# Four-layer attention and mixture-of-experts stack over four sequences

A Trainium2 kernel in Tile, and a series of changes to it. Each change is traced through the code, then its result is given.

The kernel takes four sequences of 512 tokens through attention and feed-forward layers, of which layers 1 and 3 send each token to two of eight experts. Each stage is a Python generator, and `Streams.run` always advances the ready generator with the lowest priority number, so its modelled times and its counters such as `bulk`, `acc` and `moe` settle only the order in which instructions are coded. The framework orders the engines by the tiles that they read and write. The `wp` pool holds work tiles with a slot count per tag from `BUFS`, else from the call's `bufs` or two, and PSUM is split into five `psA` and three `psB` tiles of one bank each. `expert_tiles` gathers rows and expert weights by indirect DMA, runs the two products of each 128-row tile one step apart, and stores the results in DRAM, from where `combine` gathers them back.

## The inputs

The reference program's inputs, by name, type and shape:

~~~text
L0_attn_x: float32 [4, 512, 128]
L0_attn_norm1_w: float32 [128]
L0_attn_norm2_w: float32 [128]
L0_attn_in_proj_w: float32 [640, 128]
L0_attn_out_proj_w: float32 [128, 128]
L0_attn_fc_w: float32 [512, 128]
L0_attn_proj_w: float32 [128, 512]
L0_ffn_w_up: float32 [512, 128]
L0_ffn_w_down: float32 [128, 512]
L1_attn_q_heads: float32 [128, 128]
L1_attn_k_heads: float32 [128, 128]
L1_attn_v_heads: float32 [128, 128]
L1_attn_output_proj: float32 [128, 128]
L1_ffn_router_w: float32 [128, 8]
L1_ffn_w1: float32 [8, 128, 512]
L1_ffn_b1: float32 [8, 512]
L1_ffn_w2: float32 [8, 512, 128]
L1_ffn_b2: float32 [8, 128]
L1_ffn_sw1: float32 [128, 512]
L1_ffn_sb1: float32 [512]
L1_ffn_sw2: float32 [512, 128]
L1_ffn_sb2: float32 [128]
L2_attn_W_qkv: float32 [128, 384]
L2_attn_b_qkv: float32 [384]
L2_attn_W_proj: float32 [128, 128]
L2_attn_b_proj: float32 [128]
L2_ffn_Win: float32 [128, 64]
L2_ffn_bin_: float32 [64]
L2_ffn_W1: float32 [64, 16]
L2_ffn_b1: float32 [64, 16]
L2_ffn_W2: float32 [64, 16]
L2_ffn_b2: float32 [64]
L2_ffn_Wout: float32 [64, 128]
L2_ffn_bout: float32 [128]
L3_attn_w_qkv: float32 [128, 384]
L3_attn_w_out: float32 [128, 128]
L3_attn_b_out: float32 [128]
L3_attn_void_q: float32 [1, 16, 1, 8]
L3_attn_void_k: float32 [1, 16, 1, 8]
L3_attn_void_v: float32 [1, 16, 1, 8]
L3_attn_attention_trace: float32 [16, 1, 1]
L3_attn_temperature_factor: float32 [16, 1, 1]
L3_ffn_ln_gamma: float32 [128]
L3_ffn_ln_beta: float32 [128]
L3_ffn_router_w: float32 [8, 128]
L3_ffn_gate_up_w: float32 [8, 512, 128]
L3_ffn_down_w: float32 [8, 128, 256]
~~~

## The kernel

This version passes the check below. Parts that the changes do not touch are left out, as marked.

~~~python
import math
from collections import deque
from contextlib import ExitStack
import numpy as np
import concourse.bass as bass
import concourse.tile as tile
from concourse import mybir
from concourse.masks import make_identity
from concourse._compat import with_exitstack
F32 = mybir.dt.float32
F32R = mybir.dt.float32r
BF16 = mybir.dt.bfloat16
I32 = mybir.dt.int32
AF = mybir.ActivationFunctionType
ALU = mybir.AluOpType
AX = mybir.AxisListType
P = 128
NB = 4
S = 512
NT = 4
H = 16
DK = 8
NE = 8
CAP = 640
NS = CAP // P
RES = float(1.0 / np.sqrt(2.0))
LN_EPS = 1e-5
F32EPS = float(np.finfo(np.float32).eps)
NEG = -1.0e30
_STAGES = 8
def _slopes(n):
    start = 2 ** (-(2 ** (-(math.log2(n) - 3))))
    return [start * start**i for i in range(n)]
SLOPES = _slopes(H)
SMALL = (
# ... lines 36 to 38 left out
CF = 860
CS = 220
CT = 430
LAT = 150
class Streams:
    def __init__(self):
        self.now = 0.0
        self.free = {"V": 0.0, "A": 0.0, "G": 0.0}
        self.live = []
        self.done = set()
        self.sem = {}
    def emit(self, pe, *chain, after=0.0):
        t = max(self.now, after)
        if pe:
            self.now = t = t + pe
        for e, ns in chain:
            t = self.free[e] = max(self.free[e], t + LAT) + ns
        return t + LAT
    def add(self, prio, gen, key=None):
        self.live.append([prio, len(self.live), gen, key, 0.0])
    def ready(self, w):
        if w is None:
            return True
        if isinstance(w, (int, float)):
            return w <= self.now
        if isinstance(w, tuple) and w[0] == "sem":
            return self.sem.get(w[1], 0) > 0
        return w in self.done
    def run(self):
        while self.live:
            c = [s for s in self.live if self.ready(s[4])]
            if not c:
                ts = [s[4] for s in self.live if isinstance(s[4], (int, float))]
                assert ts, [(s[3], s[4]) for s in self.live]
                self.now = min(ts)
                continue
            s = min(c, key=lambda v: (v[0], v[1]))
            try:
                s[4] = next(s[2])
            except StopIteration:
                self.live.remove(s)
                self.done.add(s[3])
    def acquire(self, name):
        yield ("sem", name)
        self.sem[name] -= 1
    def release(self, name):
        self.sem[name] += 1
@with_exitstack
def seq_kernel(ctx: ExitStack, tc: tile.TileContext, A: dict, out: bass.AP):
    nc = tc.nc
    ctx.enter_context(nc.allow_low_precision(reason="float32r operands are exact splits"))
    cp = ctx.enter_context(tc.tile_pool(name="cp", bufs=1))
    wp = ctx.enter_context(tc.tile_pool(name="wp", bufs=2))
    ps = ctx.enter_context(tc.tile_pool(name="ps", bufs=4, space=bass.MemoryType.PSUM))
    dp = ctx.enter_context(tc.tile_pool(name="dp", bufs=1, space=bass.MemoryType.DRAM))
    def const(shape, name, dt=F32):
        return cp.tile(shape, dt, tag=name, name=name)
    BUFS = dict(
        xt=5, xT=2, mT=1, oT=1, hT=2, xs=2, x1=2, hc=4, pt=4, t0=2, t1=2, t2=2, t3=2, t4=2, t5=2, t6=2,
        p0=1, p1=1, sq_scr=1, ph2=1, ph8=1, win=1, av=2, ot=2, wq=2, num=1,
        zk=3, me_x=3, me_w=3, me_t=3, me_y=2, yg=3, oh_lo=1, oh_hi=1, oh_rhs=1, row1=1,
    )
    SAME = dict(
        ta="t0", pre="t1", kt="t2", vs="t3", qs="t4", q2="t5", tg="t6", rqx="t5",
        hi="p0", lo="p1", s2="t4", rows_f="t6",
        t_pos="t0", raw="me_w", tern="me_w", bout="sq_scr",
    )
    for i_ in range(8):
        SAME[f"f2h{i_}"] = ("t0", "t1", "t2", "t3", "t5", "t6", "x1", "hT")[i_]
    for i_ in range(4):
        SAME[f"gsq{i_}"] = f"t{i_}"
    ALT, alt = {}, [None]
    def work(shape, tag, dt=F32, bufs=None):
        tag = SAME.get(tag, tag)
        if alt[0] is not None and tag in ALT:
            v = ALT[tag].popleft()
            ALT[tag].append(v)
            n = int(np.prod(shape[1:]))
            v = v[:, :n]
            return v if len(shape) == 2 else v.rearrange("p (a b) -> p a b", a=shape[1]) if len(shape) == 3 else v.rearrange("p (a b c) -> p a b c", a=shape[1], b=shape[2])
        return wp.tile(shape, dt, tag=tag, name=tag, bufs=BUFS.get(tag, bufs or 2))
    def psA():
        return ps.tile([P, 512], F32, tag="A", name="psA", bufs=5)
    def psB():
        return ps.tile([P, 512], F32, tag="B", name="psB", bufs=3)
    S_ = Streams()
    emit = S_.emit
    V, SC, G, T = nc.vector, nc.scalar, nc.gpsimd, nc.tensor
    def wload(layer):
        t = work([P, 4, P], "wq")
        nc.sync.dma_start(t, A[layer + "_w"].rearrange("p (i d) -> p i d", i=4))
        return {k: t[:, i, :] for i, k in enumerate("qkvo")}
    X = {}
# ... lines 132 to 134 left out
    small = const([P, A["small"].shape[1]], "small")
    for b in range(NB):
        X[b] = work([P, NT, P], "xt")
        nc.sync.dma_start(X[b], A["x"][b].rearrange("(t p) d -> p t d", p=P))
        if b == 0:
            nc.scalar.dma_start(w_in, A["l0_w"][:, :640])
# ... lines 141 to 158 left out
    AW = {"c": l1w}
# ... lines 160 to 180 left out
    QS = [const([P, 4, 512], f"QS{i}", F32R) for i in range(2)]
    KS = const([P, 4, 512], "KS", F32R)
    VW = H * 9 + 24
    VA = [const([P, NT, VW], f"VA{i}") for i in range(2)]
    ZK, zc = [], [0]
    def zk_new():
        z = work([P, 4, 512], "zk", dt=F32R)
        G.memset(z.bitcast(F32), 0.0)
        ZK.append(z)
        emit(0, ("G", 1900))
# ... lines 191 to 211 left out
    ALT["hc"] = deque(alt_t)
    def rpow(dst, src, mul, add, n):
        G.tensor_scalar(dst, src, mul, add, op0=ALU.mult, op1=ALU.add)
        G.tensor_tensor(dst, dst, mhalf[:, :n], op=ALU.pow)
    def rsqrt(x, n, tag):
# ... lines 217 to 227 left out
        return y
    def layernorm(r, dst=None):
        st = work([P, NT, 6], "ln_st")
        mv = work([P, NT, 2], "ln_mv")
        rs = work([P, NT], "ln_rs")
        for t in range(NT):
            V.bn_stats(st[:, t, :], r[:, t, :])
        for t in range(NT):
            V.bn_aggr(mv[:, t, :], st[:, t, :])
        rpow(rs, mv[:, :, 1], 1.0, LN_EPS, NT)
        dst = r if dst is None else dst
        for t in range(NT):
            V.tensor_scalar(dst[:, t, :], r[:, t, :], mv[:, t, 0:1], rs[:, t : t + 1], op0=ALU.subtract, op1=ALU.mult)
        return dst
    def transpose4(src):
        pt = psA()
        for t in range(NT):
            T.transpose(pt[:, t * P : (t + 1) * P], src[:, t, :], ident)
        return pt
    def toT(src, tag="xT"):
        pt = transpose4(src)
        xT = work([P, 512], tag)
        SC.copy(xT, pt)
        return xT
    def sumsq(x):
        ss = work([P, NT], "ss")
        scr = work([P, P], "sq_scr")
        for t in range(NT):
            V.tensor_tensor_reduce(scr, x[:, t, :], x[:, t, :], 1.0, 0.0, ALU.mult, ALU.add, ss[:, t : t + 1])
        return ss
    def scaled_tok(x, r, eng):
        xs = work([P, NT, P], "xs")
        for t in range(NT):
            eng.tensor_scalar(xs[:, t, :], x[:, t, :], r[:, t : t + 1], None, op0=ALU.mult)
        return xs
    def mm_tok(lhs_list, rhs_list, pt=None):
        pt = psA() if pt is None else pt
        v = pt.rearrange("p (t d) -> p t d", t=NT)
        n = len(lhs_list)
        for t in range(NT):
            for c in range(n):
                T.matmul(v[:, t, :], lhs_list[c][:, t * P : (t + 1) * P], rhs_list[c], start=(c == 0), stop=(c == n - 1))
        return v
    def acc_tok(v, lhs, rhs, first, last):
        for t in range(NT):
            T.matmul(v[:, t, :], lhs[:, t * P : (t + 1) * P], rhs, start=(first and t == 0), stop=(last and t == NT - 1))
    def psT():
        return psA().rearrange("p (t d) -> p t d", t=NT)
    LNC = (("V", 1100), ("G", 1250), ("V", 1000))
    def rmsT(x, nw):
        ss = sumsq(x)
        r = work([P, NT], "rms_r")
        rpow(r, ss, 1.0 / 128, 1e-6, NT)
        xs = scaled_tok(x, r, V)
        yield emit(0, ("V", 800), ("G", 1250), ("V", 800))
        pt = transpose4(xs)
        hT = work([P, 512], "hT")
        SC.activation(hT, pt, AF.Copy, scale=nw[:, 0:1])
        yield emit(CT, ("A", 571))
        return hT
# ... lines 288 to 290 left out
        def proj(i):
            pt = psA()
            T.matmul(pt, w_in[:, i * P : (i + 1) * P], h1, start=True, stop=True)
            return pt
# ... lines 295 to 379 left out
    def ternary(raw, w):
# ... lines 381 to 391 left out
        V.tensor_scalar(w, w, -1.0, None, op0=ALU.mult)
    def inv_rms(dst, ss, n):
        G.tensor_scalar(dst, ss, 1.0 / n, None, op0=ALU.mult)
        G.tensor_tensor(dst, dst, phalf, op=ALU.pow)
        G.tensor_scalar(dst, dst, 1e-8, None, op0=ALU.add)
        G.tensor_tensor(dst, dst, mone, op=ALU.pow)
    TW = {}
# ... lines 399 to 446 left out
    PB, AT, ST = {}, {}, {}
# ... lines 448 to 497 left out
    def keys_alone(b, kind, g):
        zk = ZK[zc[0] % 3]
        zc[0] += 1
        for i in range(4):
            nc.sync.dma_start(zk[32 * i : 32 * i + 32, i, :].bitcast(F32), KS[32 * i : 32 * i + 32, g, :].bitcast(F32))
        AT[b, kind]["zk", g] = zk
        AT[b, kind]["zt", g] = emit(0) + 3500
    MT, ET = [], []
    def attn_max(b, kind, g):
        st = AT[b, kind]
        qs, zk = QS[st["si"]], st["zk", g]
        yield st["zt", g]
        m = work([P, NT, 4], "m")
        for qt in range(NT):
            N = (qt + 1) * P if kind == "c" else 512
            for i in range(4):
                pS = psA()
                T.matmul(pS[:, :N], qs[:, g, qt * P : (qt + 1) * P], zk[:, i, :N], start=True, stop=True)
                if kind == "v":
                    V.tensor_reduce(m[:, qt, i : i + 1], pS, axis=AX.X, op=ALU.max)
                else:
                    win = (cmask if kind == "c" else PB["awin"])[:, 384 - qt * P : 384 - qt * P + N]
                    V.tensor_tensor_reduce(pS[:, :N], pS[:, :N], win, 1.0, 2 * NEG, ALU.add, ALU.max, m[:, qt, i : i + 1])
                MT.append(emit(CS * N / 512, ("V", 70 + 1.04 * N)))
                yield MT[-3] - LAT if len(MT) > 2 else None
        if kind == "v":
            svoid, pvoid = st["svoid"], st["pvoid"]
            sv = svoid.rearrange("p t (j g) -> p t j g", g=4)[:, :, :, g]
            V.tensor_tensor(m, m, sv, op=ALU.max)
            pvs = work([P, NT, 4], "pvs")
            V.tensor_tensor(pvs, sv, m, op=ALU.subtract)
            SC.activation(pvoid[:, :, g, :], pvs, AF.Exp)
        mm = work([P, NT, 8], "mm", dt=F32R)
        V.tensor_scalar(mm[:, :, 0:4], m, -1.0, None, op0=ALU.mult)
        V.scalar_tensor_tensor(mm[:, :, 4:8], m, -1.0, mm[:, :, 0:4].bitcast(F32), op0=ALU.mult, op1=ALU.subtract)
        yield emit(0, ("V", 300))
        pT = psA()
        for t in range(NT):
            T.transpose(pT[:8, t * P : (t + 1) * P], mm[:, t, :].bitcast(F32), ident)
        mT = work([8, 512], "mT", dt=F32R)
        SC.copy(mT, pT[:8])
        yield emit(CT, ("A", 478))
        for w_ in range(2):
            nc.sync.dma_start(qs[3 + 16 * w_ : 3 + 16 * w_ + 97 : 32, g, :].bitcast(F32), mT[4 * w_ : 4 * w_ + 4].bitcast(F32))
        ST["max", b, kind, g] = emit(0) + 2800
    def attn_exp(order):
        lag, pav = None, None
        units = [(b, kind, g, kt) for b, kind in order for g in range(4) for kt in range(NT)]
        def values(b, kind, g, kt, q0, pts, t):
            nonlocal pav
            yield t
            va = VA[AT[b, kind]["si"]]
            if kt == 0:
                pav = psA()
            for i in range(4):
                h = 4 * i + g
                T.matmul(pav[32 * i : 32 * i + 32, q0:], va[:, kt, 9 * h : 9 * h + 32], pts[i // 2][:, i % 2, q0:], start=(kt == 0), stop=(kt == NT - 1))
            emit(920 * (512 - q0) / 512)
            if kt == NT - 1:
                av = work([P, 512], "av")
                SC.copy(av, pav)
                S_.add(0.5, attn_norm(b, kind, g, av, emit(0, ("A", 478))), ("norm", b, kind, g))
                S_.done.add(("expg", b, kind, g))
# ... lines 561 to 563 left out
        for b, kind, g, kt in units:
            if kt == 0:
                if lag is not None and ("max", b, kind, g) not in S_.done:
                    yield from values(*lag)
                    lag = None
                yield ("max", b, kind, g)
                yield ST["max", b, kind, g]
                if g == 0:
                    AT[b, kind]["ot"] = work([P, NT, H, DK], "ot")
            st = AT[b, kind]
            qs, zk = QS[st["si"]], st["zk", g]
            q0 = kt * P if kind == "c" else 0
            k1 = kt * P
            pts = []
            for pr in range(2):
                pt = work([P, 2, 512], "pt")
                for jj in range(2):
                    i = 2 * pr + jj
                    h = 4 * i + g
                    pS = psB()
                    T.matmul(pS[:, q0:], zk[:, i, k1 : k1 + P], qs[:, g, q0:], start=True, stop=kind != "a")
                    if kind == "a":
                        T.matmul(pS[:, k1 : k1 + P], identb, adist, start=False, stop=True)
# ... lines 587 to 592 left out
                if kind == "c":
# ... lines 594 to 597 left out
                    t = emit(0, ("G", 360), after=t)
                pts.append(pt)
                yield ET[-3] - LAT if len(ET) > 2 else None
            if lag is not None:
                yield from values(*lag)
            lag = (b, kind, g, kt, q0, pts, t)
        yield from values(*lag)
    def attn_norm(b, kind, g, av, t):
        yield t
        st = AT[b, kind]
        ot = st["ot"]
        pq = psA()
        for t in range(NT):
            T.transpose(pq[:, t * P : (t + 1) * P], av[:, t * P : (t + 1) * P], ident)
# ... lines 612 to 620 left out
                PB["l3vv"].rearrange("p (j g d) -> p g j d", g=4, d=DK)[:, g].unsqueeze(1).to_broadcast([P, NT, 4, DK]), op=ALU.mult,
            )
            V.tensor_tensor(num, pqv[:, :, :, 0:DK], num, op=ALU.add)
            src = num
        else:
            V.reciprocal(den, pqv[:, :, :, 8])
            src = pqv[:, :, :, 0:DK]
        V.tensor_tensor(
            ot.rearrange("p t (j g) d -> p t g j d", g=4)[:, :, g], src,
            den.unsqueeze(3).to_broadcast([P, NT, 4, DK]), op=ALU.mult,
        )
        yield emit(CT, ("V", 650 if kind == "v" else 370))
    def attn_fin(b, kind):
        w = AW[kind]
        x, ot = X[b], AT[b, kind]["ot"]
        if kind != "c":
            bo = PB["l2bo" if kind == "a" else "l3bo"]
            G.tensor_tensor(x, x, bo.unsqueeze(1).to_broadcast([P, NT, P]), op=ALU.add)
        oT = toT(ot.rearrange("p t h d -> p t (h d)"), tag="oT")
        yield emit(CT, ("A", 478))
        po = mm_tok([oT], [w["o"]])
        V.tensor_tensor(x, po, x, op=ALU.add)
        X[b] = layernorm(x)
        yield emit(CF, ("V", 602), *LNC)
    def top1(dst, src, tmp, n):
        mx = work([P, n, 1], "t1_mx")
        V.tensor_reduce(mx, src, axis=AX.X, op=ALU.max)
        V.tensor_tensor(tmp, src, mx.to_broadcast([P, n, NE]), op=ALU.is_equal)
        V.tensor_tensor(tmp, tmp, ebase.unsqueeze(1).to_broadcast([P, n, NE]), op=ALU.mult)
        V.tensor_reduce(mx, tmp, axis=AX.X, op=ALU.max)
        V.tensor_tensor(dst, tmp, mx.to_broadcast([P, n, NE]), op=ALU.is_equal)
    def softmax_e(lg, n, eps=None):
        mx = work([P, n, 1], "t1_mx")
        V.tensor_reduce(mx, lg, axis=AX.X, op=ALU.max)
        V.tensor_tensor(lg, lg, mx.to_broadcast([P, n, NE]), op=ALU.subtract)
        SC.activation(lg, lg, AF.Exp)
        V.tensor_reduce(mx, lg, axis=AX.X, op=ALU.add)
        if eps:
            V.tensor_scalar(mx, mx, eps, None, op0=ALU.add)
        V.reciprocal(mx, mx)
        V.tensor_tensor(lg, lg, mx.to_broadcast([P, n, NE]), op=ALU.mult)
    NN = NB * NT
    J1, J3 = 2 * 2 * NT + NE - 1, 2 * NT + NE - 1
    lg = const([P, NN, NE], "lg")
    gm = const([P, NN, 2, NE], "gm")
    gr = const([P, NN + 1, 2, NE], "gr")
    V.memset(gr[:, 0], 0.0)
    gpos = const([P, NN, 2], "gpos")
    xd = [dp.tile([2 * S, P], F32, name=f"xd{p}") for p in range(NB // 2)]
    GT = {}
    def choices(m, g):
        tmp = work([P, NT, NE], "g_tmp", bufs=1)
        g2 = work([P, NT, NE], "g_g2", bufs=1)
        top1(m[:, :, 0], g, tmp, NT)
        V.tensor_tensor(g2, g, m[:, :, 0], op=ALU.mult)
        V.tensor_tensor(g2, g, g2, op=ALU.subtract)
        top1(m[:, :, 1], g2, tmp, NT)
    def pick(dst, m, v, tmp):
        V.tensor_tensor(tmp, m, v, op=ALU.mult)
        V.tensor_reduce(dst, tmp, axis=AX.X, op=ALU.add)
    def positions(m, r):
        pp = psA()[:, : NT * 2 * NE]
        T.matmul(pp, tri, m.rearrange("p t c e -> p (t c e)"), start=True, stop=False)
        T.matmul(pp, onesq, r.rearrange("p t c e -> p (t c e)"), start=False, stop=True)
        return pp.rearrange("p (t c e) -> p t c e", t=NT, c=2)
    def pack(m, pos, r0, r1, nt, J, nums, name):
        yield from S_.acquire("pack")
        pc = psA()[:, : 4 * NE].rearrange("p (a c e) -> p a c e", a=2, c=2)
        T.matmul(pc[:, 0], onesq, r0, start=True, stop=True)
        T.matmul(pc[:, 1], onesq, r1, start=True, stop=True)
        cnt = work([P, 2, 2, NE], "k_cnt", bufs=1)
        V.tensor_copy(cnt, pc)
        n = work([P, 2, NE], "k_n", bufs=1)
        V.tensor_tensor(n, cnt[:, 1], cnt[:, 0], op=ALU.subtract)
        ne = work([P, NE, 1], "k_ne", bufs=1)
        V.tensor_tensor(ne[:, :, 0], n[:, 0], n[:, 1], op=ALU.add)
        t16 = work([P, NE, 16], "k_t16", bufs=1)
        V.tensor_tensor(t16, ne.to_broadcast([P, NE, 16]), iota_h[:, :16].unsqueeze(1).to_broadcast([P, NE, 16]), op=ALU.is_gt)
        tl = work([P, NE], "k_tl", bufs=1)
        V.tensor_reduce(tl, t16, axis=AX.X, op=ALU.add)
        cum = work([P, NE], "k_cum", bufs=1)
        V.tensor_tensor_scan(cum, onesq[:, :NE], tl, 0.0, ALU.mult, ALU.add)
        base = work([P, 2, NE], "k_base", bufs=1)
        V.tensor_tensor(tl, cum, tl, op=ALU.subtract)
# ... lines 705 to 728 left out
        K = 2 * NT
        yield emit(0, ("V", 2000))
        rows_ = []
        for h in range(nt // NT):
# ... lines 733 to 743 left out
            yield emit(0, ("V", 2000))
            pt = psA()[:, : 2 * J]
            for k in range(K):
                T.matmul(pt, ol[:, k], rhs[:, k].rearrange("p a c -> p (a c)"), start=(k == 0), stop=(k == K - 1))
            rw = work([P, 2 * J], "k_rw")
            V.tensor_copy(rw, pt)
            rows_.append(rw)
            emit(300, ("V", 150))
        if len(rows_) > 1:
# ... lines 753 to 755 left out
        V.scalar_tensor_tensor(tab, rw[:, J:], float(P), rw[:, :J], op0=ALU.mult, op1=ALU.add)
        GT[name] = (idx, tab, eix)
        S_.release("pack")
        yield emit(0, ("V", 300))
    def expert_tiles(name, src, nrows, wsrc, wlen, J, first, second):
        idx, tab, eix = GT[name]
        dst = dp.tile([J * P, P], F32, name="y_" + name)
        GT["y", name] = dst
        def fetch(j):
            xe = work([P, P], "me_x")
            we = work([P, 1156], "me_w")
            for t_, s_, n_, ix in ((xe, src, nrows, tab), (we[:, :wlen], wsrc, NE * P, eix)):
                G.indirect_dma_start(
                    out=t_, out_offset=None, in_=s_, in_offset=bass.IndirectOffsetOnAxis(ap=ix[:, j : j + 1], axis=0),
                    bounds_check=n_ - 1, oob_is_err=False,
                )
            return xe, we, emit(0, ("G", 2100)) + 3000
        yield from S_.acquire("moe")
        yield from S_.acquire("bulk")
        def tokens(xe, we, t):
            yield t
            pt = psA()
            T.transpose(pt[:, :P], xe, ident)
            xeT = work([P, P], "me_t")
            SC.copy(xeT, pt[:, :P])
            return xeT, we, emit(110, ("A", 200))
        q = deque(fetch(j) for j in range(2))
        cur = yield from tokens(*q.popleft())
        lag = None
        for j in range(J + 1):
            nxt = None
            if j < J:
                xeT, we, t = cur
                yield t
                nxt = (we, *first(j, we, xeT))
            if j + 1 < J:
                cur = yield from tokens(*q.popleft())
            if lag is not None:
                wl, hid, t = lag
                yield t
                py = psA()[:, :P]
                ye = work([P, P], "me_y")
                t = second(py, hid, wl, ye)
                if j + 2 <= J:
                    yield None
            if j + 2 < J:
                q.append(fetch(j + 2))
            if lag is not None:
                yield t
                nc.sync.dma_start(dst[(j - 1) * P : j * P], ye)
            lag = nxt
        S_.release("moe")
        S_.release("bulk")
        yield emit(0, ("A", 200)) + 2500
    def l1_first(j, we, xeT):
        ph = psA()
        for c in range(4):
            T.matmul(ph[:, c * P : (c + 1) * P], we[:, c * P : (c + 1) * P], xeT, start=True, stop=True)
        u = work([P, 4, P], "t0" if j % 2 else "t2")
        V.tensor_tensor(u, ph.rearrange("p (c s) -> p c s", c=4), we[:, 1024:1028].unsqueeze(2).to_broadcast([P, 4, P]), op=ALU.add)
        hid = work([P, 4, P], "t1" if j % 2 else "t3")
        SC.activation(hid, u, AF.Tanh, scale=0.5)
        V.scalar_tensor_tensor(hid, hid, 1.0, u, op0=ALU.add, op1=ALU.mult)
        return hid, emit(CF, ("V", 602), ("A", 478), ("V", 602))
    def l1_second(py, hid, we, ye):
        for c in range(4):
            T.matmul(py, hid[:, c], we[:, 512 + c * P : 512 + (c + 1) * P], start=(c == 0), stop=(c == 3))
        V.scalar_tensor_tensor(ye, py, 0.5, we[:, 1028:1156], op0=ALU.mult, op1=ALU.add)
        return emit(CF, ("V", 200))
    def l3_first(j, we, xeT):
        ph = psA()
        for c in range(4):
            T.matmul(ph[:, c * P : (c + 1) * P], we[:, c * P : (c + 1) * P], xeT, start=True, stop=True)
        hid = work([P, 4, P], "t1" if j % 2 else "t3")
        pg, pu = ph[:, :256].rearrange("p (c s) -> p c s", c=2), ph[:, 256:].rearrange("p (c s) -> p c s", c=2)
        SC.activation(hid[:, 2:4], pg, AF.Tanh, scale=0.5)
        V.scalar_tensor_tensor(hid[:, 2:4], hid[:, 2:4], 1.0, pg, op0=ALU.add, op1=ALU.mult)
        V.tensor_tensor(hid[:, 0:2], pu, hid[:, 2:4], op=ALU.mult)
        return hid, emit(CF, ("A", 280), ("V", 330), ("V", 330))
    def l3_second(py, hid, we, ye):
        for c in range(2):
            T.matmul(py, hid[:, c], we[:, 512 + c * P : 512 + (c + 1) * P], start=(c == 0), stop=(c == 1))
        SC.activation(ye, py, AF.Copy, scale=0.5)
        return emit(CF / 2, ("A", 200))
    def combine(b, name, t0, weight):
        x = X[b]
        idx = GT[name][0]
        for t in range(NT):
            for i in range(2):
                yg = work([P, P], "yg")
                G.indirect_dma_start(
                    out=yg, out_offset=None, in_=GT["y", name],
                    in_offset=bass.IndirectOffsetOnAxis(ap=idx[:, t0 + t, i : i + 1], axis=0),
                    bounds_check=GT["y", name].shape[0] - 1, oob_is_err=False,
                )
                if weight is None:
                    V.tensor_tensor(x[:, t, :], yg, x[:, t, :], op=ALU.add)
                else:
                    V.scalar_tensor_tensor(x[:, t, :], yg, weight[:, b * NT + t, i : i + 1], x[:, t, :], op0=ALU.mult, op1=ALU.add)
        t = emit(0, ("G", 8300)) + 2000
        yield t - 4000
        X[b] = layernorm(x)
        yield emit(0, *LNC, after=t)
# ... lines 859 to 878 left out
    def l1_pack(p):
        n0, n1 = p * 2 * NT, (p + 1) * 2 * NT
        return pack(gm[:, n0:n1], gpos[:, n0:n1], gr[:, n0], gr[:, n1], 2 * NT, J1, iota_s[:, : 2 * NT].unsqueeze(2).to_broadcast([P, 2 * NT, 2]), f"e{p}")
    def l1_experts(p):
        return expert_tiles(f"e{p}", xd[p], 2 * S, A["l1_ew"], 1156, J1, l1_first, l1_second)
# ... lines 884 to 906 left out
    SW = {}
    def shared(b):
# ... lines 909 to 922 left out
        for c in range(5):
            if c < 4:
# ... lines 925 to 928 left out
                hid = work([P, 512], "hc")
                SC.activation(hid, u, AF.Tanh, scale=0.5)
                V.scalar_tensor_tensor(hid, hid, 1.0, u, op0=ALU.add, op1=ALU.mult)
                t = emit(CF, ("A", 571), ("A", 478), ("V", 602))
                yield tp if c else None
            if c:
                acc_tok(v, prev, mo_sw2[:, c - 1, :], c == 1, False)
                emit(CF)
                yield t if c == 4 else None
            prev, tp = hid, t
        for t in range(NT):
            T.matmul(v[:, t, :], onesq[0:1], mo_sb2, start=False, stop=(t == NT - 1))
        V.scalar_tensor_tensor(x, v, 0.05, x, op0=ALU.mult, op1=ALU.add)
        S_.release("acc")
        S_.release("bulk")
        yield emit(CF, ("V", 602))
    def l2_ffn(b):
        x = X[b]
        yield from S_.acquire("bulk")
        xT = toT(x, tag="t5")
        yield emit(CT, ("A", 478))
        pS = psA()
        T.matmul(pS, PB["f2_win"], xT, start=True, stop=True)
        s_ = work([P, 512], "s2")
        SC.activation(s_, pS, AF.Identity, bias=f2_bin[:, 0:1])
        yield emit(CF, ("A", 571))
        yield from S_.acquire("acc")
        v = psT()
        for p_ in range(8):
            h = work([P, 512], f"f2h{p_}")
            V.tensor_scalar(h, s_, f2_w1[:, p_ : p_ + 1], PB["nb1"][:, p_ : p_ + 1], op0=ALU.mult, op1=ALU.max)
            yield emit(0, ("V", 400))
            for t in range(NT):
                T.matmul(v[:, t, :], h[:, t * P : (t + 1) * P], PB["wfold"][:, p_, :], start=(p_ == 0 and t == 0), stop=False)
            emit(CF)
        for t in range(NT):
            T.matmul(v[:, t, :], onesq[0:1], PB["cvec"], start=False, stop=(t == NT - 1))
        V.tensor_tensor(x, v, x, op=ALU.add)
        X[b] = layernorm(x)
        S_.release("acc")
        S_.release("bulk")
        yield emit(CF, ("V", 602), *LNC)
    def l3_gate(b):
        x = X[b]
        yield from S_.acquire("gate")
        xf = layernorm(x, dst=work([P, NT, P], "xt"))
        V.tensor_tensor(xf, xf, PB["f3_g"].unsqueeze(1).to_broadcast([P, NT, P]), op=ALU.mult)
        V.tensor_tensor(xf, xf, PB["f3_b"].unsqueeze(1).to_broadcast([P, NT, P]), op=ALU.add)
        G.tensor_tensor(x, x, x, op=ALU.add)
        yield emit(0, *LNC, ("V", 1200))
        xfT = toT(xf)
        yield emit(CT, ("A", 478))
        pl = psA()
        pv = pl[:, : NT * NE].rearrange("p (t e) -> p t e", t=NT)
        for t in range(NT):
            T.matmul(pv[:, t, :], xfT[:, t * P : (t + 1) * P], f3_r, start=True, stop=True)
        lg = work([P, NT, NE], "lg3")
        V.tensor_scalar(lg, pv, -10000.0, 10000.0, op0=ALU.max, op1=ALU.min)
        emit(200, ("V", 150))
        softmax_e(lg, NT, eps=1e-8)
        V.tensor_scalar(lg, lg, 1e-8, 1.0, op0=ALU.max, op1=ALU.min)
        m = work([P, NT, 2, NE], "g3_m")
        choices(m, lg)
        r = work([P, NT + 1, 2, NE], "g3_r")
        V.memset(r[:, 0], 0.0)
        for t in range(NT):
            V.tensor_tensor(r[:, t + 1], r[:, t], m[:, t], op=ALU.add)
        tmp = work([P, NT, 2, NE], "k_tmp")
        gs = work([P, NT, 2, 1], "g3_gs")
        for i in range(2):
            pick(gs[:, :, i, 0], m[:, :, i], lg, tmp[:, :, 0])
        yield emit(0, ("V", 200), ("A", 120), ("V", 4000))
        pp = positions(m, r[:, :NT])
        pos = work([P, NT, 2], "g3_pos")
        pick(pos, m, pp, tmp)
        emit(200, ("V", 300))
        xg = dp.tile([2 * S, P], F32, name=f"xg{b}")
        GT["xg", b] = xg
        for i in range(2):
            xs = work([P, NT, P], "xs")
            V.tensor_tensor(xs, xf, gs[:, :, i].to_broadcast([P, NT, P]), op=ALU.mult)
            nc.sync.dma_start(xg[i * S : (i + 1) * S].rearrange("(t p) d -> p t d", p=P), xs)
        emit(0, ("V", 1200))
        S_.release("gate")
        yield from pack(m, pos, r[:, 0], r[:, NT], NT, J3, iota_s[:, : 2 * NT].rearrange("p (c t) -> p t c", c=2), f"f{b}")
    def l3_experts(b):
        return expert_tiles(f"f{b}", GT["xg", b], 2 * S, A["l3_ew"], 768, J3, l3_first, l3_second)
    def fill(dst, part):
        nc.sync.dma_start(dst[3:128:4].bitcast(F32), rows[32 * part : 32 * part + 32].unsqueeze(1).to_broadcast([32, 4, 512]).bitcast(F32))
    def l2_begin():
        l2w = AW["a"] = wload("l2")
# ... lines 1020 to 1022 left out
        sc = work([P, P], "sq_scr")
        nc.sync.dma_start(sc, A["c_slope"].rearrange("a b -> (a b)").partition_broadcast(P))
        V.reciprocal(sc, sc)
        V.scalar_tensor_tensor(l2w["q"], sc, 1.0 / math.sqrt(DK), l2w["q"], op0=ALU.mult, op1=ALU.mult)
        w0 = work([P, 2048], "ph8")
        for i, n in enumerate(("l2_bv", "l2_bo", "l2_win", "l2_wout", "l3_bo", "l3_vv", "l3_gamma", "l3_beta")):
            nc.sync.dma_start(w0[:, i * P : (i + 1) * P], A[n] if n in ("l2_win", "l2_wout") else A[n].partition_broadcast(P))
        nc.sync.dma_start(w0[:, 1024:1920], A["c_awin"])
        keys = ("l2bv", "l2bo", "f2_win", "f2_wout", "l3bo", "l3vv", "f3_g", "f3_b")
        PB.update({k: w0[:, i * P : (i + 1) * P] for i, k in enumerate(keys)}, awin=w0[:, 1024:1920])
# ... lines 1033 to 1064 left out
    N_ = _STAGES
    def fin(b):
        nc.sync.dma_start(out[b].rearrange("(t p) d -> p t d", p=P), X[b])
    def seq(*parts):
        for g in parts:
            if isinstance(g, tuple):
                yield g
            elif callable(g):
                r = g()
                if r is not None:
                    yield from r
            else:
                yield from g
# ... lines 1078 to 1092 left out
    def maxima(order):
        for b, kind in order:
            for g in range(4):
                yield ("zk", b, kind, g)
                yield from attn_max(b, kind, g)
                S_.done.add(("max", b, kind, g))
# ... lines 1099 to 1102 left out
            def prepare(b=b, kind=kind, i=i):
                part = 1 if kind == "a" else 3
                def keys():
                    if kfree_[i]:
                        yield kfree_[i]
                    if kind != (order[i - 1][1] if i else last_kind[0]):
                        fill(KS, part)
                if kind != (order[i - 2][1] if i >= 2 else last_kind[0]):
                    fill(QS[i % 2], 0 if kind == "a" else 2)
                return attn_prep(b, kind, i % 2, keys)
# ... lines 1113 to 1119 left out
    def l0(b):
        yield from l0_attn(b)
        if N_ >= 2:
            yield from l0_ffn(b)
    def in_turn(gen):
        yield from S_.acquire("bulk")
        yield from gen
        S_.release("bulk")
    def apart(gen):
        while True:
            alt[0] = True
            w = next(gen, "end")
            alt[0] = None
            if w == "end":
                return
            yield w
    S_.add(0, begin(), ("begin",))
    S_.sem.update(bulk=2, acc=2, moe=1, gate=1, pack=1)
    BS = range(NB)
    order = [(b, "c") for b in BS]
    if N_ >= 5:
        order += [(0, "a"), (1, "a"), (0, "v"), (2, "a"), (1, "v"), (3, "a"), (2, "v"), (3, "v")] if N_ >= 7 else [(b, "a") for b in BS]
    def ready(b, kind):
        if kind == "c":
            return [("l0", b)]
        return [("comb", b), ("l2w",)] if kind == "a" else [("f2", b), ("l3w",)]
# ... lines 1146 to 1148 left out
    if N_ >= 4:
        for b in BS:
            S_.add(0.7, seq(("fin", b, "c"), lambda b=b: route(b)), ("route", b))
            S_.add(3, seq(("route", b), lambda b=b: shared(b)), ("sh", b))
        for p in range(NB // 2):
            rd = [("route", b) for b in (2 * p, 2 * p + 1)]
            S_.add(0.7, seq(*rd, lambda p=p: l1_pack(p)), ("pack", p))
            S_.add(2.5, seq(("pack", p), lambda p=p: l1_experts(p)), ("ex", p))
        S_.add(0.6, seq(*[("route", b) for b in BS], weights), ("weights",))
        for b in BS:
            S_.add(0.65, seq(("weights",), ("ex", b // 2), ("sh", b), lambda b=b: combine(b, f"e{b // 2}", b % 2 * NT, GT["gs"])), ("comb", b))
    if N_ >= 5:
        l0s = [("l0", b) for b in BS]
        S_.add(0.9, seq(*l0s, l2_begin), ("l2w",))
        S_.add(0.9, seq(("fin", NB - 1, "c"), l3_begin), ("l3w",))
        S_.add(0.9, seq(*[("sh", b) for b in BS], l2_fold), ("fold",))
    for b in BS:
        last = ("fin", b, "c") if N_ == 3 else ("comb", b) if N_ == 4 else ("fin", b, "a")
        if N_ >= 6:
            S_.add(0.8, seq(("fin", b, "a"), ("fold",), lambda b=b: l2_ffn(b)), ("f2", b))
            last = ("f2", b)
        if N_ >= 7:
            last = ("fin", b, "v")
        if N_ >= 8:
            S_.add(0.7, seq(("fin", b, "v"), lambda b=b: l3_gate(b)), ("gate3", b))
            S_.add(2.5, seq(("gate3", b), lambda b=b: l3_experts(b)), ("ex3", b))
            S_.add(0.65, seq(("ex3", b), lambda b=b: combine(b, f"f{b}", 0, None)), ("f3", b))
            last = ("f3", b)
        S_.add(0, seq(last, lambda b=b: fin(b)), ("out", b))
    S_.run()
def _layouts(i):
    c = np.ascontiguousarray
    f = lambda n: np.asarray(i[n])
    perm32 = np.array([(4 * a + g) * 8 + d for a in range(4) for d in range(8) for g in range(4)])
    col = lambda v: c(v.reshape(-1, 1))
    chunks = lambda w: c(w.reshape(-1, P, w.shape[1]).transpose(1, 0, 2))
    A = {"x": c(f("L0_attn_x"))}
    A["l0_in"] = c(f("L0_attn_in_proj_w").T)
    A["l0_n1"] = col(f("L0_attn_norm1_w"))
    A["l0_n2"] = col(f("L0_attn_norm2_w"))
    A["l0_out"] = c(f("L0_attn_out_proj_w").T)
    A["l0_fc"] = c(f("L0_attn_fc_w").T)
    A["l0_proj"] = chunks(f("L0_attn_proj_w").T)
    A["l0_up"] = c(f("L0_ffn_w_up").T)
    A["l0_down"] = chunks(f("L0_ffn_w_down").T)
    A["l1_q"] = c(f("L1_attn_q_heads").T[:, perm32])
# ... lines 1195 to 1277 left out
def kernel(**inputs):
# ... lines 1279 to 1284 left out
    for name, a in arrays.items():
        feed[f"in_{name}_dram"] = a
        aps[name] = nc.dram_tensor(f"in_{name}_dram", a.shape, mybir.dt.from_np(a.dtype), kind="ExternalInput").ap()
    o = nc.dram_tensor("out_0_dram", (NB, S, P), F32, kind="ExternalOutput").ap()
# ... lines 1289 to 1293 left out
~~~

## The check

Each version is built for the chip and then run in the instruction-level simulator with its race detector on. The run must end, and the outputs must be finite and agree with the reference within bounds. A version can fail by a data race (a PSUM bank conflict among them), a semaphore race, a deadlock, NaN or inf, wrong values, a read of memory that it has not written, or a refusal by the build. The simulator fills memory that was never written with NaN and refuses most reads of bytes that still belong to an earlier tile. Tile gives a tile its slot at its first write; tiles of one tag take their slots in the order in which the code first writes them, while other ready work may be reordered; a deadlock over slots is found when the kernel is built.

## Change 1, to the kernel above

~~~diff
--- before.py
+++ after.py
@@ -968,7 +968,56 @@
         S_.release("acc")
         S_.release("bulk")
         yield emit(CF, ("V", 602), *LNC)
-    def l3_gate(b):
+    def l3_dense(b):
+        x = X[b]
+        xf, lg = GT["dense"]
+        yield from S_.acquire("bulk")
+        yield from S_.acquire("acc")
+        po = psT()
+        def tokens(e):
+            xe = work([P, NT, P], "xs")
+            for t in range(NT):
+                G.tensor_scalar(xe[:, t, :], xf[:, t, :], lg[:, t, e : e + 1], None, op0=ALU.mult)
+            return xe, emit(0, ("G", 800))
+        nxt = tokens(0)
+        prev = tp = None
+        for e in range(NE):
+            gu = work([P, 512], f"t{e % 2}")
+            nc.sync.dma_start(gu, A["l3_ew"][e * P : (e + 1) * P, :512])
+            dn = work([P, 256], f"t{2 + e % 2}")
+            nc.sync.dma_start(dn, A["l3_ew"][e * P : (e + 1) * P, 512:768])
+            xe, t = nxt
+            yield t
+            xeT = toT(xe, tag="hT")
+            t = emit(CT, ("A", 478))
+            if e + 1 < NE:
+                nxt = tokens(e + 1)
+            yield t
+            for c in range(2):
+                pg = psA()
+                T.matmul(pg, gu[:, c * P : (c + 1) * P], xeT, start=True, stop=True)
+                sg = work([P, 512], "t4")
+                SC.activation(sg, pg, AF.Silu)
+                emit(CF, ("A", 478))
+                pu = psA()
+                T.matmul(pu, gu[:, 256 + c * P : 256 + (c + 1) * P], xeT, start=True, stop=True)
+                hid = work([P, 512], "hc")
+                V.tensor_tensor(hid, pu, sg, op=ALU.mult)
+                t = emit(CF, ("V", 602))
+                yield tp
+                if prev is not None:
+                    acc_tok(po, *prev, False)
+                    emit(CF)
+                prev = (hid, dn[:, c * P : (c + 1) * P], e + c == 0)
+                tp = t
+        yield tp
+        acc_tok(po, *prev, True)
+        V.tensor_tensor(x, po, x, op=ALU.add)
+        X[b] = layernorm(x)
+        S_.release("acc")
+        S_.release("bulk")
+        yield emit(CF, ("V", 602), *LNC)
+    def l3_gate(b, dense):
         x = X[b]
         yield from S_.acquire("gate")
         xf = layernorm(x, dst=work([P, NT, P], "xt"))
@@ -989,6 +1038,13 @@
         V.tensor_scalar(lg, lg, 1e-8, 1.0, op0=ALU.max, op1=ALU.min)
         m = work([P, NT, 2, NE], "g3_m")
         choices(m, lg)
+        if dense:
+            V.tensor_tensor(m[:, :, 0], m[:, :, 0], m[:, :, 1], op=ALU.add)
+            V.tensor_tensor(lg, lg, m[:, :, 0], op=ALU.mult)
+            S_.release("gate")
+            yield emit(0, ("V", 200), ("A", 120), ("V", 4000))
+            GT["dense"] = xf, lg
+            return
         r = work([P, NT + 1, 2, NE], "g3_r")
         V.memset(r[:, 0], 0.0)
         for t in range(NT):
@@ -1170,9 +1226,12 @@
         if N_ >= 7:
             last = ("fin", b, "v")
         if N_ >= 8:
-            S_.add(0.7, seq(("fin", b, "v"), lambda b=b: l3_gate(b)), ("gate3", b))
-            S_.add(2.5, seq(("gate3", b), lambda b=b: l3_experts(b)), ("ex3", b))
-            S_.add(0.65, seq(("ex3", b), lambda b=b: combine(b, f"f{b}", 0, None)), ("f3", b))
+            S_.add(0.7, seq(("fin", b, "v"), lambda b=b: l3_gate(b, b == NB - 1)), ("gate3", b))
+            if b < NB - 1:
+                S_.add(2.5, seq(("gate3", b), lambda b=b: l3_experts(b)), ("ex3", b))
+                S_.add(0.65, seq(("ex3", b), lambda b=b: combine(b, f"f{b}", 0, None)), ("f3", b))
+            else:
+                S_.add(3, seq(("gate3", b), lambda b=b: l3_dense(b)), ("f3", b))
             last = ("f3", b)
         S_.add(0, seq(last, lambda b=b: fin(b)), ("out", b))
     S_.run()
~~~

For the last batch, the change replaces layer 3's gathered expert path with `l3_dense`, which runs all `NE` experts on every token scaled by its masked gate weight and accumulates in `po`. Two things are to be checked: whether `xf`, `lg` and the `t0` to `t3` tiles keep their slots until their last reads, and whether `po` sums every expert's product under a single `start`.

`xt` has five slots. The four `X[b]` tiles keep one each, since `layernorm(x)` writes in place, and `xf` takes the fifth. Earlier gates read their `xf` last before `S_.release("gate")`, and `order` ends with `(3, "v")`. `lg` has one of two `lg3` slots; both tiles are last read in `tokens(7)`. A `gu` tile is last read by the `c` = 1 matmul into `pu`, a `dn` tile by `acc_tok` in the next expert's `c` = 0 pass, or after the loop for the last expert. Each returns to its tag only at expert `e + 2`, so `l3_dense` keeps one live tile per tag. `l3_first` keeps one `hid` in `t1` and one in `t3`, so two slots serve both streams.

`po` is 512 fp32 columns, one bank. `start=(first and t == 0)` with `first` as `e + c == 0` is true for one of 16 × 4 = 64 matmuls. By the Trainium skill (PSUM — Partial Sum Buffer) it clears the whole bank's written bits; `t` = 1 to 3 then overwrite and later matmuls add. The loop issues fifteen products and the call after `yield tp` the sixteenth, so `po` is complete before it is added to `x`.

Verdict: it passes the check.

Result: the version passed the check.

## Change 2, on top of change 1

~~~diff
--- before.py
+++ after.py
@@ -636,7 +636,7 @@
         if kind != "c":
             bo = PB["l2bo" if kind == "a" else "l3bo"]
             G.tensor_tensor(x, x, bo.unsqueeze(1).to_broadcast([P, NT, P]), op=ALU.add)
-        oT = toT(ot.rearrange("p t h d -> p t (h d)"), tag="oT")
+        oT = toT(ot.rearrange("p t h d -> p t (h d)"), tag="xT")
         yield emit(CT, ("A", 478))
         po = mm_tok([oT], [w["o"]])
         V.tensor_tensor(x, po, x, op=ALU.add)
@@ -779,7 +779,7 @@
             xeT = work([P, P], "me_t")
             SC.copy(xeT, pt[:, :P])
             return xeT, we, emit(110, ("A", 200))
-        q = deque(fetch(j) for j in range(2))
+        q = deque(fetch(j) for j in range(3))
         cur = yield from tokens(*q.popleft())
         lag = None
         for j in range(J + 1):
@@ -798,8 +798,8 @@
                 t = second(py, hid, wl, ye)
                 if j + 2 <= J:
                     yield None
-            if j + 2 < J:
-                q.append(fetch(j + 2))
+            if j + 3 < J:
+                q.append(fetch(j + 3))
             if lag is not None:
                 yield t
                 nc.sync.dma_start(dst[(j - 1) * P : j * P], ye)
@@ -1020,7 +1020,7 @@
     def l3_gate(b, dense):
         x = X[b]
         yield from S_.acquire("gate")
-        xf = layernorm(x, dst=work([P, NT, P], "xt"))
+        xf = layernorm(x, dst=work([P, NT, P], "t6"))
         V.tensor_tensor(xf, xf, PB["f3_g"].unsqueeze(1).to_broadcast([P, NT, P]), op=ALU.mult)
         V.tensor_tensor(xf, xf, PB["f3_b"].unsqueeze(1).to_broadcast([P, NT, P]), op=ALU.add)
         G.tensor_tensor(x, x, x, op=ALU.add)
~~~

The change moves `oT` to tag `xT` and the gate's `xf` to tag `t6`, and makes `expert_tiles` fetch three tiles ahead throughout. Two things are to be checked: whether each `me_w` slot is released by work that does not itself wait on a later `fetch`, and whether `xf` can hold a `t6` slot until `l3_dense` last reads it without blocking another `t6` tile.

Three fetches fill the three `me_w` slots, and step `j` then calls `fetch(j + 3)`, which needs tile `j`'s slot. Tile `j` is last read by `second` in step `j + 1`, and up to there that step uses only tiles `j`, `j + 1` and `j + 2`. The transpose of `tokens` reads only `xe`. Tile `j + 1`'s `me_w` tile is first read by `first` in step `j + 1`, and its slot is freed by `second` of tile `j - 2`, whose `py` was coded in step `j - 1`, an earlier `psA` tile. No release waits for a later fetch, and `q` gives 0, 1, 2, 3 and on, each once.

`t6` has two slots. A gate whose `dense` is false reads `xf` last in the multiply into `xs`, before `S_.release("gate")`. The last batch's `xf` lives until `tokens(7)`, and `l3_dense` takes no other `t6` tile on the way. The second slot remains for `f2h5`, which the four matmuls of its own pass free.

`oT` in `xT` is read only by `mm_tok`, and `xfT` only by the router matmuls, so each frees its slot without waiting for another `xT` tile.

Verdict: it passes the check.

Result: the version passed the check.

## Change 3, to the kernel above

~~~diff
--- before.py
+++ after.py
@@ -536,10 +536,9 @@
             T.transpose(pT[:8, t * P : (t + 1) * P], mm[:, t, :].bitcast(F32), ident)
         mT = work([8, 512], "mT", dt=F32R)
         SC.copy(mT, pT[:8])
-        yield emit(CT, ("A", 478))
         for w_ in range(2):
             nc.sync.dma_start(qs[3 + 16 * w_ : 3 + 16 * w_ + 97 : 32, g, :].bitcast(F32), mT[4 * w_ : 4 * w_ + 4].bitcast(F32))
-        ST["max", b, kind, g] = emit(0) + 2800
+        ST["max", b, kind, g] = emit(CT, ("A", 478)) + 2500
     def attn_exp(order):
         lag, pav = None, None
         units = [(b, kind, g, kt) for b, kind in order for g in range(4) for kt in range(NT)]
@@ -679,10 +678,11 @@
         V.tensor_tensor(tmp, m, v, op=ALU.mult)
         V.tensor_reduce(dst, tmp, axis=AX.X, op=ALU.add)
     def positions(m, r):
-        pp = psA()[:, : NT * 2 * NE]
-        T.matmul(pp, tri, m.rearrange("p t c e -> p (t c e)"), start=True, stop=False)
-        T.matmul(pp, onesq, r.rearrange("p t c e -> p (t c e)"), start=False, stop=True)
-        return pp.rearrange("p (t c e) -> p t c e", t=NT, c=2)
+        pp = psA()[:, : NT * 2 * NE].rearrange("p (t c e) -> p t c e", t=NT, c=2)
+        for t in range(NT):
+            T.matmul(pp[:, t], tri, m[:, t], start=True, stop=False)
+            T.matmul(pp[:, t], onesq, r[:, t], start=False, stop=True)
+        return pp
     def pack(m, pos, r0, r1, nt, J, nums, name):
         yield from S_.acquire("pack")
         pc = psA()[:, : 4 * NE].rearrange("p (a c e) -> p a c e", a=2, c=2)
~~~

The change drops the yield before the `mT` DMAs in `attn_max`, adjusts the time stored in `ST`, and splits the matmuls of `positions` by token tile. Two things are to be checked: whether every read of `qs` in `attn_exp` is ordered after the DMAs that write its maxima rows, and whether each `pp[:, t]` keeps its complete sum when the next tile's `start=True` matmul reaches that bank.

The two DMAs that write rows 3 and 19, in steps of 32, of `qs` stay coded after `SC.copy(mT, pT[:8])`, and their read of `mT` depends on that copy. `maxima` adds `("max", b, kind, g)` to `S_.done` only once `attn_max` has returned, and `attn_exp` yields on that key at `kt == 0` before it codes a score matmul of the group. The matmuls reading `qs[:, g, q0:]` thus follow the DMAs in the code, and the framework makes them wait for the data. The dropped yield and the number in `ST` only move the moment at which a generator resumes.

In `positions` each `pp[:, t]` is 16 of 64 columns in one bank. The `tri` matmul overwrites them and sets their written bits; the `onesq` matmul follows on the same engine and adds. The next tile's `start=True`, which the framework keeps behind that pair because it serializes accesses to one bank of a tile, clears the bits of the whole bank. The Trainium skill (PSUM — Partial Sum Buffer) states that only bits are cleared, not data. No later matmul writes a finished slice, so `pick` reads four complete sums.

Verdict: it passes the check.

Result: the version passed the check.

## Change 4, on top of change 2

~~~diff
--- before.py
+++ after.py
@@ -94,9 +94,9 @@
     def const(shape, name, dt=F32):
         return cp.tile(shape, dt, tag=name, name=name)
     BUFS = dict(
-        xt=5, xT=2, mT=1, oT=1, hT=2, xs=2, x1=2, hc=4, pt=4, t0=2, t1=2, t2=2, t3=2, t4=2, t5=2, t6=2,
+        xt=4, xT=2, mT=1, hT=2, xs=2, x1=2, hc=4, pt=4, t0=2, t1=2, t2=2, t3=2, t4=2, t5=2, t6=2,
         p0=1, p1=1, sq_scr=1, ph2=1, ph8=1, win=1, av=2, ot=2, wq=2, num=1,
-        zk=3, me_x=3, me_w=3, me_t=3, me_y=2, yg=3, oh_lo=1, oh_hi=1, oh_rhs=1, row1=1,
+        zk=3, me_x=3, me_w=4, me_t=3, me_y=2, yg=2, oh_lo=1, oh_hi=1, oh_rhs=1, row1=1,
     )
     SAME = dict(
         ta="t0", pre="t1", kt="t2", vs="t3", qs="t4", q2="t5", tg="t6", rqx="t5",
@@ -798,8 +798,8 @@
                 t = second(py, hid, wl, ye)
                 if j + 2 <= J:
                     yield None
-            if j + 3 < J:
-                q.append(fetch(j + 3))
+            if j + 2 < J:
+                q.append(fetch(j + 2))
             if lag is not None:
                 yield t
                 nc.sync.dma_start(dst[(j - 1) * P : j * P], ye)
~~~

The change sets `xt` to four slots, `yg` to two and `me_w` to four, removes the `oT` entry, and makes the loop of `expert_tiles` call `fetch(j + 2)` after three initial fetches. Two things are to be checked: whether the new `BUFS` counts fit SBUF and cover each tag's live tiles, and whether `q` yields each tile exactly once and in the order of `j`.

The fourth `me_w` slot adds 1156 × 4 = 4624 bytes per partition; one `xt` slot fewer takes back 2048 and one `yg` slot 512, so `wp` grows by 2064 before padding. No tile in the printed lines names `oT` any more, so its entry costs nothing. `xt` holds only the four `X[b]` tiles, since `xf` lies in `t6`. Each `yg` tile is consumed by the vector instruction after its gather, so two slots serve. Slot counts settle when a tile gets memory, not which rows a fetch brings.

`q` begins as tiles 0, 1, 2. Steps 0, 1 and 2 append `fetch(2)`, `fetch(3)` and `fetch(4)`, so the queue delivers 0, 1, 2, 2, 3, 4. Tile 2 comes twice, and from step 3 on step `j` computes tile `j - 1` with that tile's rows and weights. The store still puts step `j` in block `j` of `dst`.

`J1` is 23 and `J3` is 15, so twenty or twelve blocks hold the preceding tile's results, and the last tile is fetched but never popped. `combine` gathers by `idx`, which counts in true tile numbers, and adds wrong rows to `x`.

Verdict: it gives wrong values.

Result: the version gave wrong values.

~~~text
output 0 (4, 512, 128): relative error 9.551e-01 (under 2e-2 is asked for); farthest at (0, 127, 78): 3.5049924850463867 for -2.113298177719116
~~~

## Change 5, on top of change 1

~~~diff
--- before.py
+++ after.py
@@ -968,9 +968,8 @@
         S_.release("acc")
         S_.release("bulk")
         yield emit(CF, ("V", 602), *LNC)
-    def l3_dense(b):
+    def l3_dense(b, xf, lg):
         x = X[b]
-        xf, lg = GT["dense"]
         yield from S_.acquire("bulk")
         yield from S_.acquire("acc")
         po = psT()
@@ -982,10 +981,8 @@
         nxt = tokens(0)
         prev = tp = None
         for e in range(NE):
-            gu = work([P, 512], f"t{e % 2}")
-            nc.sync.dma_start(gu, A["l3_ew"][e * P : (e + 1) * P, :512])
-            dn = work([P, 256], f"t{2 + e % 2}")
-            nc.sync.dma_start(dn, A["l3_ew"][e * P : (e + 1) * P, 512:768])
+            we = work([P, 1156], "me_w")
+            nc.sync.dma_start(we[:, :768], A["l3_ew"][e * P : (e + 1) * P])
             xe, t = nxt
             yield t
             xeT = toT(xe, tag="hT")
@@ -995,12 +992,12 @@
             yield t
             for c in range(2):
                 pg = psA()
-                T.matmul(pg, gu[:, c * P : (c + 1) * P], xeT, start=True, stop=True)
+                T.matmul(pg, we[:, c * P : (c + 1) * P], xeT, start=True, stop=True)
                 sg = work([P, 512], "t4")
                 SC.activation(sg, pg, AF.Silu)
                 emit(CF, ("A", 478))
                 pu = psA()
-                T.matmul(pu, gu[:, 256 + c * P : 256 + (c + 1) * P], xeT, start=True, stop=True)
+                T.matmul(pu, we[:, 256 + c * P : 256 + (c + 1) * P], xeT, start=True, stop=True)
                 hid = work([P, 512], "hc")
                 V.tensor_tensor(hid, pu, sg, op=ALU.mult)
                 t = emit(CF, ("V", 602))
@@ -1008,7 +1005,7 @@
                 if prev is not None:
                     acc_tok(po, *prev, False)
                     emit(CF)
-                prev = (hid, dn[:, c * P : (c + 1) * P], e + c == 0)
+                prev = (hid, we[:, 512 + c * P : 512 + (c + 1) * P], e + c == 0)
                 tp = t
         yield tp
         acc_tok(po, *prev, True)
@@ -1043,7 +1040,7 @@
             V.tensor_tensor(lg, lg, m[:, :, 0], op=ALU.mult)
             S_.release("gate")
             yield emit(0, ("V", 200), ("A", 120), ("V", 4000))
-            GT["dense"] = xf, lg
+            yield from l3_dense(b, xf, lg)
             return
         r = work([P, NT + 1, 2, NE], "g3_r")
         V.memset(r[:, 0], 0.0)
@@ -1227,12 +1224,11 @@
             last = ("fin", b, "v")
         if N_ >= 8:
             S_.add(0.7, seq(("fin", b, "v"), lambda b=b: l3_gate(b, b == NB - 1)), ("gate3", b))
+            last = ("gate3", b)
             if b < NB - 1:
                 S_.add(2.5, seq(("gate3", b), lambda b=b: l3_experts(b)), ("ex3", b))
                 S_.add(0.65, seq(("ex3", b), lambda b=b: combine(b, f"f{b}", 0, None)), ("f3", b))
-            else:
-                S_.add(3, seq(("gate3", b), lambda b=b: l3_dense(b)), ("f3", b))
-            last = ("f3", b)
+                last = ("f3", b)
         S_.add(0, seq(last, lambda b=b: fin(b)), ("out", b))
     S_.run()
 def _layouts(i):
~~~

The change runs `l3_dense` inside the last batch's `l3_gate` generator and loads each expert's weights as one `me_w` tile instead of `t0` to `t3` tiles. Two things are to be checked: whether `l3_dense` and `expert_tiles` can share the three `me_w` slots without a circular wait through `psA` tiles, and whether `fin` stores the last batch only after `l3_dense` has finished `X[b]`.

`l3_dense` now runs at `l3_gate`'s priority 0.7, ahead of `l3_experts` at 2.5, and `bulk` of 2 admits both. After `fetch(j + 2)` in step `j`, `expert_tiles` yields with tiles `j`, `j + 1` and `j + 2` in all three `me_w` slots, none yet read by its `second`. Let `l3_dense` code `we` for expert 0 and its `pg` there.

The DMA into `we` needs a slot. The first to come free is tile `j`'s, through `T.matmul(py, hid[:, c], ...)` of `l3_second` in step `j + 1`. That `py` is a `psA` tile coded after `pg`, and tiles of tag `A` are first written in code order, so `py` waits for `pg`. The matmul into `pg` reads `we`, which has no slot. The circle is closed: `we`, tile `j`, `py`, `pg`, `we`. Later transposes into `psA` stop too, so the `xs` and `me_x` tiles they read stay held.

`fin` is ordered: `last` is `("gate3", b)`, and that key enters `S_.done` only when the generator containing `l3_dense` ends. The slots still deadlock.

Verdict: it deadlocks.

Result: the version deadlocked.

~~~text
DeadlockException: Deadlock detected!
Tile me_w_13947 (needed by I-13948, InstDMACopy from kernel.py::985) is waiting for a slot of tag 'me_w' (without tag= or offset=, a tile's tag is its name) of pool 'wp' (bufs=3); all of that tag's slots are held by me_w_13807, me_w_13855, me_w_13924.
Tile me_x_14210 (needed by I-14214, InstDMACopy from kernel.py::768) is waiting for a slot of tag 'me_x' (without tag= or offset=, a tile's tag is its name) of pool 'wp' (bufs=3); all of that tag's slots are held by me_x_13923, me_x_14004, me_x_14107.
Tile xs_14045 (needed by I-14046, InstTensorScalarPtr from kernel.py::979) is waiting for a slot of tag 'xs' (without tag= or offset=, a tile's tag is its name) of pool 'wp' (bufs=2); all of that tag's slots are held by xs_13956, xs_13990.
[cut]
~~~
